# A change to a kernel

A Trainium2 kernel in raw Bass for eight cores. Each change is traced through the code before it is run; then its result is given, and at the end why.

## The inputs

From the reference program:

~~~python
kernel_name = 'mk_recurrent_d1_jaxref_1024_638c44'
def setup_inputs(seed: int = 0):
    np.random.seed(seed)
    _w = jnp.asarray
    def _L0_attn_setup():
        import jax, jax.numpy as jnp
        import numpy as np
        D_MODEL = 1024
        N_HEADS = 16
        def get_freqs(seq, n_dim):
            inv = 1.0 / 10000.0 ** (jnp.arange(0, n_dim, 2, dtype=jnp.float32) / n_dim)
            pos = jnp.arange(seq, dtype=jnp.float32)
            return pos[:, None] * inv[None, :]
        def rope(x, freq):
            xf = x.astype(jnp.float32)
            x1 = xf[..., 0::2]
            x2 = xf[..., 1::2]
            cos = jnp.cos(freq)[None, :, None, :]
            sin = jnp.sin(freq)[None, :, None, :]
            r1 = x1 * cos - x2 * sin
            r2 = x1 * sin + x2 * cos
            out = jnp.stack([r1, r2], axis=-1).reshape(x.shape)
            return out.astype(x.dtype)
        key = jax.random.key(seed)
        k1, k2, k3, k4, k5 = jax.random.split(key, 5)
        batch, seq = (2, 2048)
        x = jax.random.normal(k1, (batch, seq, D_MODEL), dtype=jnp.float16)
        scale = jnp.float16(0.02)
        qw = jax.random.normal(k2, (D_MODEL, D_MODEL), dtype=jnp.float16) * scale
        kw = jax.random.normal(k3, (D_MODEL, D_MODEL), dtype=jnp.float16) * scale
        vw = jax.random.normal(k4, (D_MODEL, D_MODEL), dtype=jnp.float16) * scale
        ow = jax.random.normal(k5, (D_MODEL, D_MODEL), dtype=jnp.float16) * scale
        return {'x': x, 'qw': qw, 'kw': kw, 'vw': vw, 'ow': ow}
    _L0_attn_in = _L0_attn_setup()
    def _L0_ffn_setup():
        import jax, jax.numpy as jnp
        import numpy as np
        K = 2
        key = jax.random.key(seed)
        k1, k2, k3, k4 = jax.random.split(key, 4)
        B, S, D, E, O = (4, 2048, 1024, 8, 1024)
        x = jax.random.normal(k1, (B, S, D), dtype=jnp.float32)
        Wg = jax.random.normal(k2, (E, D), dtype=jnp.float32) * 0.02
        We = jax.random.normal(k3, (E, O, D), dtype=jnp.float32) * (1.0 / np.sqrt(D))
        be = jax.random.normal(k4, (E, O), dtype=jnp.float32) * 0.01
        return {'x': x, 'Wg': Wg, 'We': We, 'be': be}
    _L0_ffn_in = _L0_ffn_setup()
    _d = {
        "L0_attn_x": _L0_attn_in["x"],
        "L0_attn_qw": _L0_attn_in["qw"],
        "L0_attn_kw": _L0_attn_in["kw"],
        "L0_attn_vw": _L0_attn_in["vw"],
        "L0_attn_ow": _L0_attn_in["ow"],
        "L0_ffn_Wg": _L0_ffn_in["Wg"],
        "L0_ffn_We": _L0_ffn_in["We"],
        "L0_ffn_be": _L0_ffn_in["be"],
    }
    _x0 = _d["L0_attn_x"]
    _d["L0_attn_x"] = jax.random.normal(jax.random.fold_in(jax.random.key(seed), 1), (16, 2048, 1024), dtype=_x0.dtype)
    del _x0
    return _d
~~~

## The kernel

This version passes the check below. Parts that the changes do not touch are left out, as marked.

~~~python
import contextlib
import numpy as np
import concourse.bass as bass
import concourse.mybir as mybir
from concourse.bass_utils import run_bass_kernel_spmd
F32 = mybir.dt.float32
F16 = mybir.dt.float16
I32 = mybir.dt.int32
ALU = mybir.AluOpType
AF = mybir.ActivationFunctionType
AX = mybir.AxisListType
NCORE = 8
D = 1024
S = 2048
NSEQ = 2
T = NSEQ * S
NT = T // 128
NTS = S // 128
NH = 16
HD = 64
NCH = 8
NE = 8
NQG = 4
NG = T // 512
NSLOT = T * 2 // 128 + NE - 1
NROW = NSLOT * 128
EPS16 = float(np.float16(1e-5))
NHP = NH // 2
VP = 192
XG = 4
NGRP = (NSLOT + XG - 1) // XG
SC = 1.0 / 32.0
YR = 8
GA = 5
POOL_ADDS = 28
FRONT_TO = 100
OUT_FROM = 270
RAW = 7
LAST_TILES = 4
MOE_LEAD = 2 * XG
LEAD_PAIRS = 14
LEAD_PART = 0.6
W_LATE = [2 * c + 1 for c in range(NCH)]
LATE_AT = {(i, 0, NCH - 1): x for i, x in enumerate((3, 5, 11, 13, 15))}
MOE_SPLIT = (NSLOT // XG - 1) * XG
QK = [(g, pr) for g in range(GA) for pr in range(8)]
for _lo in (0, 4):
    QK += [(g, pr) for g in range(GA, NG) for pr in range(_lo, _lo + 4)]
USE = [8 * i for i in range(GA)] + [8 * GA + 4 * i for i in range(6)]
USE_OF = [max(u for u in range(len(USE)) if USE[u] <= gp) for gp in range(64)]
USE_LAST = [(USE + [64])[u + 1] - 1 for u in range(len(USE))]
SCATTER = (list(range(8)) + list(range(14, 20)) + list(range(8, 14))
           + list(range(20, NT)))
GATE_ORDER = (0, 1, 2, 4, 5, 6, 3, 7)
TURNS = {}
GATES = {}
def _turn(slot, pos, t, gated=True):
    TURNS.setdefault((slot, pos), []).append((t, gated))
    if gated:
        nxt = (slot, pos + 1) if pos < 15 else (slot + 1, 0)
        GATES.setdefault(nxt, []).append(t)
for _i in range(4):
    _turn(0, 10 + _i, 4 + _i)
# ... lines 64 to 73 left out
SUMS = {(0, 10): 0, (0, 15): 1, (1, 5): 2, (1, 10): 3, (1, 15): 4, (2, 7): 5,
        (2, 11): 6}
SCALE = {(0, 8): (4, 5), (0, 9): (6, 7), (0, 14): (8, 9), (0, 15): (10, 11),
# ... lines 77 to 79 left out
PIECES = {}
# ... lines 81 to 84 left out
STAT_ORDER = (2, 4, 5, 6, 3, 7)
ROOT = {(0, 12): 2, (1, 1): 4, (1, 6): 5, (1, 11): 6, (2, 0): 3, (2, 5): 7}
RC = {t: t + 1 for t in range(4)}
# ... lines 88 to 90 left out
TURN_SEQ = [(t, True) for t in range(4)]
# ... lines 92 to 94 left out
SCALE_SEQ = [0, 1, 2, 3]
# ... lines 96 to 98 left out
SCALED = {t: i + 1 for i, t in enumerate(SCALE_SEQ)}
GATE_SEQ = [t for g in GATE_ORDER for t in range(4 * g, 4 * g + 4)]
def first_col(qg, kc):
    return max(0, kc - 4 * qg) * 128
VISITS = ([(hu, (0, 1, 2, 3)) for hu in range(NHP)]
          + [(hu, (0, 1, 2)) for hu in range(NHP, 2 * NHP)]
          + [(hu, (3,)) for hu in range(NHP, 2 * NHP)])
STEPS = []
UNITS = []
VLAST = []
for _v, (_hu, _qgs) in enumerate(VISITS):
    for _qg in _qgs:
        _u = len(UNITS)
        _n0 = len(STEPS)
        for _kc in range(4 * _qg + 4):
            STEPS.append((_u, _v, _hu, _qg, _kc))
        UNITS.append((_v, _hu, _qg, _n0, len(STEPS) - 1))
    VLAST.append(len(STEPS) - 1)
N = len(STEPS)
NI = N // 2
DIAG = {n: i for i, n in enumerate(
    n for n in range(N) if STEPS[n][4] >= 4 * STEPS[n][3])}
VFIRST = [0] + [n + 1 for n in VLAST[:-1]]
def make_plan():
    front = []
    for t in range(4 * (GA + 1), NT):
        front.append(("tr", (t,)))
    front += [("wm", (0,)), ("wm", (1,))]
    def v_atoms(g):
        return [("v", (t, half, c)) for t in range(4 * g, 4 * g + 4)
                for half in range(2) for c in range(NCH)]
    def qk_atoms(gps):
        return [("qk", (gp, ab, c)) for gp in gps for ab in range(2)
                for c in range(NCH)]
# ... lines 133 to 135 left out
    front += qk_atoms(range(8 * GA + 12, 64))
    front.append(("fdone", 0))
    def m_unit(j, half):
        return [("moe", (j, half, c)) for c in range(NCH)]
    def o_unit(j, half):
        return [("o", (j, half, c)) for c in range(NCH)]
# ... lines 142 to 144 left out
    moe += [m_unit(j, 0) for j in range(MOE_SPLIT, NSLOT)]
    moe.append([("half0", 0)])
    moe += [m_unit(j, 1) for j in range(MOE_SPLIT, NSLOT)]
    moe.append([("begin", 0)])
    outs = [o_unit(j, half) for j in range(NT) for half in range(2)]
    g_units = [("g", (j, half)) for j in range(NT) for half in range(2)]
# ... lines 151 to 156 left out
    def load(n):
        w = 512 - first_col(STEPS[n][3], STEPS[n][4])
        act = 2 * w * 0.00083 + 0.07
        pe = 3 * w * 0.00042 + 0.05
        return act, pe
    act, pe = [], []
    for i in range(NI):
        a0, p0 = load(2 * i)
        a1, p1 = load(2 * i + 1)
        tail = i >= 2 and STEPS[2 * i - 2][0] != STEPS[2 * i - 3][0]
        act.append(a0 + a1 + (1.7 if tail else 0.0))
        pe.append(p0 + p1)
    quota = [0.0] * NI
    def spread(lo_i, hi_i, n):
        lo, hi = 0.0, 20.0
        for _ in range(60):
            lam = (lo + hi) / 2
            got = sum(max(0.0, (lam * act[i] - pe[i]) / 0.216)
                      for i in range(lo_i, hi_i))
            lo, hi = (lam, hi) if got < n else (lo, lam)
        for i in range(lo_i, hi_i):
            quota[i] = max(0.0, (lo * act[i] - pe[i]) / 0.216)
# ... lines 179 to 201 left out
    def try_aload(i):
        nonlocal a_next
        while ("half0" in seen and a_next < NG
               and (a_next < 2 or o_done >= 4 * (a_next - 2) + 3)
               and tb_done >= lastu[a_next]):
            plan.append(("aload", a_next))
            a_at[a_next] = i
            a_next += 1
    def try_gather(i):
        nonlocal y_next
        while ("begin" in seen and y_next < NT
               and (y_next < YR or (o_done >= y_next - YR
                                    and f_next > min(y_next - YR, RAW - 1)))):
            plan.append(("gather", y_next))
            y_ok[y_next] = i + (8 + y_next if y_next < YR else 6)
            y_next += 1
    def put(i, atom):
        nonlocal o_done
        kind, j = atom
        plan.append((kind, j))
        if kind in ("half0", "begin"):
            seen[kind] = i
            try_aload(i)
            try_gather(i)
        if kind == "g" and j[1] == 1:
            gated.append([j[0], 0, i])
        if kind == "o" and j[1:] == (1, NCH - 1):
            o_done = j[0]
            try_aload(i)
            try_gather(i)
    def ready(unit, i):
        if unit[0][0] != "o":
            return True
        j = unit[0][1][0]
        if j // 4 not in a_at or a_at[j // 4] > i - 4:
            return False
        return j < RAW or (f_next >= RAW and zs_at.get(j, i) < i)
    def choose(i):
        nonlocal g_last
        a_g = (len(gated) < 4 and g_units
               and y_ok.get(g_units[0][1][0], i + 1) <= i)
        other = units and ready(units[0], i)
        if a_g and not (g_last and other):
            g_last = True
            return [g_units.pop(0)]
        g_last = False
        return units.pop(0) if other else None
    def act_ops(i, most):
        nonlocal f_next
        done = 0
        for x in list(gated):
            k, stage, at = x
            if stage == 3:
                if at < i:
                    plan.append(("zs", k))
                    zs_at[k] = i
                    gated.remove(x)
            elif at < i or stage > 0:
                while x[1] < 3 and done < most:
                    plan.append(("act", (k, x[1])))
                    x[1], x[2] = x[1] + 1, i
                    done += 1
        if f_next < RAW and zs_at.get(f_next, i) < i and o_done >= f_next:
            plan.append(("fin", f_next))
            f_next += 1
            try_gather(i)
    for i in range(NI + 1):
        if i < NI:
            plan.append(("S", i))
        if due_x is not None:
            plan.append(("tailx", due_x))
            due_x = None
        act_ops(i, 3 if len(gated) > 2 else 2)
        if i < NI:
            credit += quota[i]
        while credit >= 1.0 and (units or open_) and i < NI:
            if not open_:
                open_ = choose(i) or []
                if not open_:
                    break
            atom = open_.pop(0)
            put(i, atom)
            if atom[0] == "fdone":
# ... lines 285 to 288 left out
        if i < NI and 2 * i in DIAG:
            plan.append(("cau", i))
        if i >= 1:
            plan.append(("pv", i - 1))
            n1 = 2 * i - 1
            u, v = STEPS[n1][0], STEPS[n1][1]
            for (d, ub) in [x for x in due_b if x[0] <= i]:
                plan.append(("tailb", ub))
                tb_done = ub
            due_b = [x for x in due_b if x[0] > i]
            try_aload(i)
            if UNITS[u][4] == n1:
                plan.append(("taila", u))
                due_x = u
                due_b.append((i + 2, u))
                if VLAST[v] == n1 and v + 2 < len(VISITS):
                    plan.append(("load", v + 2))
    plan.append(("tailx", due_x))
    for (d, ub) in due_b:
        plan.append(("tailb", ub))
        tb_done = ub
    try_aload(NI)
    k = NI + 1
    while units or open_:
        open_ = open_ or choose(k) or []
        if not open_:
# ... lines 315 to 317 left out
            continue
        put(k, open_.pop(0))
    return plan
def unit_of(kind, j):
    if kind in ("v", "qk", "moe", "o"):
        return (kind, j[0], j[1])
    if kind in ("tr", "wm"):
        return (kind, j[0], 0)
    if kind == "g":
        return (kind, j[0], j[1])
    return None
PLAN = make_plan()
UID = {}
for _kind, _j in PLAN:
    _u = unit_of(_kind, _j)
    if _u is not None and _u not in UID:
        UID[_u] = len(UID)
MOE_N = {}
# ... lines 336 to 338 left out
def bank(*u):
    return UID[u] % 2, UID[u] // 2
def build_nc():
    nc = bass.Bass("TRN2", target_bir_lowering=False)
    x_h = nc.dram_tensor("x_c", [T, D], F16, kind="ExternalInput").ap()
    qw_h = nc.dram_tensor("qw", [D, D], F16, kind="ExternalInput").ap()
    kw_h = nc.dram_tensor("kw", [D, D], F16, kind="ExternalInput").ap()
    vw_h = nc.dram_tensor("vw", [D, D], F16, kind="ExternalInput").ap()
    ow_h = nc.dram_tensor("ow", [D, D], F16, kind="ExternalInput").ap()
    wg_h = nc.dram_tensor("wg", [NE, D], F32, kind="ExternalInput").ap()
    we_h = nc.dram_tensor("we", [16, 128, NE * 512], F32,
                          kind="ExternalInput").ap()
    be_h = nc.dram_tensor("be", [NE, D], F32, kind="ExternalInput").ap()
    rope_h = nc.dram_tensor("c_rope", [4, 128, 1536], F32,
                            kind="ExternalInput").ap()
    tri_h = nc.dram_tensor("c_tri", [128, 128], F16, kind="ExternalInput").ap()
    idn_h = nc.dram_tensor("c_idn", [128, 128], F16, kind="ExternalInput").ap()
    rc_h = nc.dram_tensor("c_rt", [128, 9 + NSLOT], F32,
                          kind="ExternalInput").ap()
    out_h = nc.dram_tensor("out_c", [T, D], F32, kind="ExternalOutput").ap()
    we16 = nc.dram_tensor("we16", [16, 128, NE * 512], F16,
                          kind="Internal").ap()
    q_sp = nc.dram_tensor("q_sp", [NSEQ, 4, 2, 128, S], F16,
                          kind="Internal").ap()
    k_sp = nc.dram_tensor("k_sp", [NSEQ, 4, 2, 128, S], F16,
                          kind="Internal").ap()
    v_sp = nc.dram_tensor("v_sp", [NSEQ, NHP, 128, NTS, VP], F16,
                          kind="Internal").ap()
    at_sp = nc.dram_tensor("at_sp", [NSEQ, D, S], F16, kind="Internal").ap()
    wmT_sp = nc.dram_tensor("wmT_sp", [NE, T], F16, kind="Internal").ap()
    xs_sp = nc.dram_tensor("xs_sp", [NROW, D], F16, kind="Internal").ap()
    y_sp = nc.dram_tensor("y_sp", [NROW, D], F32, kind="Internal").ap()
    ctx = contextlib.ExitStack()
    with ctx:
        sbt = lambda name, shape, dt: ctx.enter_context(
            nc.sbuf_tensor(name, shape, dt))[:]
        AR = sbt("AR", [128, 102400], F16)
        ar0 = nc.sbuf_base - 204800
        def c16(off, cols):
            return AR[:, off // 2:off // 2 + cols]
        def c32(off, cols):
            return AR[:, off // 2:off // 2 + 2 * cols].bitcast(F32)
# ... lines 381 to 420 left out
        aT = [c16(32768 + 8192 * i, 4096) for i in range(2)]
        xt = [c16(106496 + 2048 * i, 1024) for i in range(4)]
        ot = [c32(114688 + 4096 * i, 1024) for i in range(3)]
        wmT2 = c16(139264, T)[0:8, :]
        raw = ([c32(16384 + 4096 * i, 1024) for i in range(4)]
# ... lines 426 to 461 left out
        PA = ctx.enter_context(nc.psum_tensor("PA", [128, 1024], F32))[:]
        PB = ctx.enter_context(nc.psum_tensor("PB", [128, 1024], F32))[:]
        PV2 = ctx.enter_context(nc.psum_tensor("PV2", [128, 1024], F32))[:]
        PC6 = ctx.enter_context(nc.psum_tensor("PC6", [128, 512], F32))[:]
        PC7 = ctx.enter_context(nc.psum_tensor("PC7", [128, 512], F32))[:]
# ... lines 467 to 469 left out
        one = lambda n: ctx.enter_context(nc.semaphore(n))
# ... lines 471 to 493 left out
        sxs, sys_, sy = ring("sxs", 2), ring("sys", 4), ring("sy", YR)
        s_fin = one("s_fin")
        saT, sxt, so = ring("saT", 2), ring("sxt", 4), ring("so", 3)
        s_sc, s_ex, s_cau, s_pv, s_pve = (one("s_sc"), one("s_ex"),
                                          one("s_cau"), one("s_pv"),
                                          one("s_pve"))
        s_ln, s_rb, s_att = one("s_ln"), one("s_rb"), one("s_att")
        s_cmb, s_sig, s_zs, s_ot = (one("s_cmb"), ring("s_sig", 3),
                                    one("s_zs"), one("s_ot"))
        s_mm, s_ev = ring("s_mm", 2), ring("s_ev", 2)
        d3 = lambda a: a.rearrange("q (t e) -> q t e", e=8)
# ... lines 505 to 510 left out
        def xnT_of(t):
            g = t // 4
            b = 2 if g == 6 else (0 if g == 7 else g % 2)
            return xnT[b].rearrange("p (c n) -> p c n", c=NCH)[
                :, :, (t % 4) * 128:(t % 4 + 1) * 128]
        def lhs_of(t, c):
            g = t // 4
            b = 2 if g == 6 else (0 if g == 7 else g % 2)
            return xnT[b][:, c * 512 + (t % 4) * 128:
                          c * 512 + (t % 4 + 1) * 128]
        def rhs_of(g, c):
            b = 2 if g == 6 else (0 if g == 7 else g % 2)
            return xnT[b][:, c * 512:(c + 1) * 512]
        def ev(e, *u):
            b, k = bank(*u)
            e.wait_ge(s_ev[b], k + 1)
        def sync_prog(e):
# ... lines 528 to 569 left out
            for kind, j in PLAN:
# ... lines 571 to 619 left out
                elif kind == "half0":
# ... lines 621 to 624 left out
                    for t in range(4):
                        e.dma_start(xt[t][:, :], x_h[rows(t), :]
                                    ).then_inc(sxt[t], 16)
                elif ((kind == "o" and j[1:] == (1, NCH - 1)
                       and j[0] >= RAW) or kind == "fin"):
                    t = j if kind == "fin" else j[0]
                    e.wait_ge(s_ot, t + 1)
                    e.dma_start(out_h[rows(t), :], ot[t % 3][:, :]
                                ).then_inc(so[t % 3], 16)
                    if t + 4 < NT:
                        e.dma_start(xt[t % 4][:, :], x_h[rows(t + 4), :]
                                    ).then_inc(sxt[t % 4], 16)
            for i in range(3):
                e.wait_ge(so[i], 16 * ((NT - i + 2) // 3))
        def load_x(e, g):
            e.dma_start(
                xn[:, 4 * g * D:4 * (g + 1) * D].rearrange(
                    "p (t d) -> p t d", t=4),
                x_h[512 * g:512 * (g + 1), :].rearrange(
                    "(t p) d -> p t d", p=128)).then_inc(sxg[g], 16)
        def load_tab(e, u):
            if u >= 2:
                e.wait_ge(s_add, USE_LAST[u - 2] + 1)
            e.dma_start(tab[u % 2][:, :], rope_h[QK[USE[u]][0] % 4, :, :]
                        ).then_inc(stab[u % 2], 16)
        def store_v(e, g):
            s, tg = g // 4, g % 4
            e.dma_start(
                v_sp[s, :, :, 4 * tg:4 * tg + 4, :].rearrange(
                    "h p t w -> p h (t w)"),
                vt.rearrange("q (h w) -> q h w", h=NHP)).then_inc(svs, 16)
        def store_qk(e, gp):
            g, pr = QK[gp]
            s, tg, jj = g // 4, g % 4, pr % 4
            sp = q_sp if pr < 4 else k_sp
            e.wait_ge(s_add, gp + 1)
            e.dma_start(
                sp[s, jj, :, :, tg * 512:(tg + 1) * 512
                   ].rearrange("r p n -> p r n"),
                stg[gp % 3].rearrange("p (r n) -> p r n", r=2)
            ).then_inc(sst[gp % 3], 16)
# ... lines 666 to 682 left out
        def load_xs(e, g):
            n = min(XG * 128, NROW - g * XG * 128)
            r0 = g * XG * 128
            e.dma_start(
                xsT[g % 2].rearrange("k (c n) -> k c n", c=NCH)[:, :, 0:n],
                xs_sp[r0:r0 + n, :], transpose=True).then_inc(sxs[g % 2], 16)
        def load_a(e, gi):
            b, s, tg = gi % 2, gi // 4, gi % 4
            last = max(u for u, un in enumerate(UNITS)
                       if un[1] // NHP == s and un[2] == tg)
            for p in range(2):
                e.wait_ge(sat[p], 16 * len(range(p, last + 1, 2)))
            if gi >= 2:
                ev(e, "o", 4 * (gi - 2) + 3, 0)
                ev(e, "o", 4 * (gi - 2) + 3, 1)
            e.dma_start(aT[b].rearrange("k (c q) -> k c q", c=NCH),
                        at_sp[s, :, tg * 512:(tg + 1) * 512].rearrange(
                            "(c k) q -> k c q", k=128)
                        ).then_inc(saT[b], 16)
        def gpsimd_prog(e):
            e.memset(zer[:, :], 0.0).then_inc(s_zer)
            e.memset(vt5[:, :, :, 1, :], 1.0).then_inc(s_von)
            e.wait_ge(s_zer, 1)
            e.dma_start(be16s[0:8, :], be_h[:, :]).then_inc(sbe, 16)
            def pool_add(gp):
                r2 = rot[gp % 2]
                if gp >= 3:
                    e.wait_ge(sst[gp % 3], 16 * (gp // 3))
                e.tensor_add(stg[gp % 3][:, :], r2[:, 0:1024],
                             r2[:, 1024:2048]).then_inc(s_add)
            for gp in range(POOL_ADDS):
                e.wait_ge(s_rope, 2 * gp + 2)
                pool_add(gp)
                if gp == 2:
                    n = NSLOT - 64
                    e.dma_start(
                        xs_sp[64 * 128:NROW, :].rearrange(
                            "(i p) d -> p i d", p=128),
                        zer.unsqueeze(1).broadcast_to([128, n, D])
                    ).then_inc(szf, 16)
                if gp >= 4 and gp % 3 == 1:
                    x = W_LATE[(gp - 4) // 3]
                    e.dma_start(we16[x, :, :], we_h[x, :, :],
                                max_dma_last_dim=4096).then_inc(scast, 16)
            bound = e.to_reg(NROW - 1)
            def zero_tails():
                e.wait_ge(s_zix, 1)
                for x in range(NE):
                    e.indirect_dma_start(
                        out=xs_sp[:, :],
                        out_offset=bass.IndirectOffsetOnAxis(
                            ap=zidx[:, x:x + 1], axis=0),
                        in_=zer[:, :], in_offset=None,
                        bounds_check=bound, oob_is_err=False
                    ).then_inc(szt, 16)
            e.wait_ge(s_pos, 1)
            e.wait_ge(szf, 16)
            for k, t in enumerate(SCATTER):
                for pi in (pos1i, pos2i):
                    e.indirect_dma_start(
                        out=xs_sp[:, :],
                        out_offset=bass.IndirectOffsetOnAxis(
                            ap=pi[:, t:t + 1], axis=0),
                        in_=xtile(t), in_offset=None,
                        bounds_check=bound, oob_is_err=False
                    ).then_inc(ssc[k // 4], 16)
                if k == 7:
                    zero_tails()
            def cast_in(x):
                e.dma_start(wcol[x][:, :], we_h[x, :, :],
                            max_dma_last_dim=4096).then_inc(swe2, 16)
            def gather(t):
                r = t % YR
                if t >= YR:
                    u = t - YR
                    if u < RAW:
                        e.wait_ge(s_fin, u + 1)
                    else:
                        ev(e, "o", u, 0)
                        ev(e, "o", u, 1)
                for pi, yb in ((pos1i, y1b), (pos2i, y2b)):
                    e.indirect_dma_start(
                        out=yb[r][:, :], out_offset=None, in_=y_sp[:, :],
                        in_offset=bass.IndirectOffsetOnAxis(
                            ap=pi[:, t:t + 1], axis=0),
                        bounds_check=bound, oob_is_err=False
                    ).then_inc(sy[r], 16)
            def late_in(x):
                e.dma_start(wcol[x][:, :], we16[x, :, :]).then_inc(swe, 16)
            def residual(t):
                e.wait_ge(sxt[t % 4], 16 * (t // 4 + 1))
                e.tensor_add(ot[t % 3][:, :], ot[t % 3][:, :],
                             xt[t % 4][:, :]).then_inc(s_ot)
            for kind, j in PLAN:
                if kind == "qk" and j[1:] == (1, NCH - 1):
                    gp = j[0]
                    ev(e, "qk", gp, 0)
                    ev(e, "qk", gp, 1)
                    if gp == 8 * GA:
                        e.wait_ge(ssc[5], 128)
                        e.wait_ge(s_tev, len(TURN_SEQ))
                        cast_in(0)
                    elif gp == 8 * GA + 2:
                        e.wait_ge(ssc[6], 128)
                        ev(e, "tr", 26, 0)
                        ev(e, "tr", 27, 0)
                        cast_in(2)
                    elif gp == 8 * GA + 4:
                        e.wait_ge(ssc[7], 128)
                        ev(e, "tr", 30, 0)
                        ev(e, "tr", 31, 0)
                        cast_in(4)
                    elif gp == 8 * GA + 8:
                        ev(e, "v", 31, 0)
                        ev(e, "v", 31, 1)
                        cast_in(6)
                        cast_in(8)
                    elif gp == 8 * GA + 11:
                        e.wait_ge(svs, 16 * NG)
                        cast_in(10)
                        cast_in(12)
                        cast_in(14)
                    elif gp == 8 * GA + 15:
                        e.wait_ge(scast, 128)
                        late_in(7)
                    elif gp == 8 * GA + 19:
                        late_in(9)
                elif kind == "fdone":
                    e.wait_ge(s_add, 64)
                    for i in range(3):
                        e.wait_ge(sst[i], 16 * len(range(i, 64, 3)))
                    late_in(1)
                elif kind == "moe" and j in LATE_AT:
                    ev(e, "moe", j[0], 0)
                    late_in(LATE_AT[j])
                elif kind == "half0":
                    ev(e, "moe", NSLOT - 1, 0)
                    e.dma_start(owS.rearrange("k (c n) -> k c n", c=NCH),
                                ow_h.rearrange("(c k) n -> k c n", k=128)
                                ).then_inc(sow, 16)
                elif kind == "begin":
                    ev(e, "moe", NSLOT - 1, 1)
                    for i in range(4):
                        e.wait_ge(sys_[i], 16 * len(range(i, 2 * NSLOT, 4)))
                elif kind == "aload":
                    load_a(e, j)
                elif kind == "gather":
                    gather(j)
                elif kind == "fin":
                    e.wait_ge(s_fin, j + 1)
                    residual(j)
                elif (kind == "o" and j[1:] == (1, NCH - 1)
                        and j[0] >= RAW):
                    ev(e, "o", j[0], 0)
                    ev(e, "o", j[0], 1)
                    residual(j[0])
        def vector_prog(e):
            e.memset(ones16[:, :], 1.0).then_inc(s_one)
            nb = [0]
            def bn(ins):
                ins.then_inc(s_bn)
                nb[0] += 1
            def tile_stats(t):
                for h in range(2):
                    o = 12 * (t % 4) + 6 * h
                    bn(e.bn_stats(bst[:, o:o + 6],
                                  xtile(t)[:, 512 * h:512 * h + 512]))
            def centre(lo, hi):
                e.wait_ge(s_bn, nb[0])
                for t in range(lo, hi):
                    o = 12 * (t % 4)
                    bn(e.bn_aggr(mv[:, 2 * t:2 * t + 2], bst[:, o:o + 12]))
                e.wait_ge(s_bn, nb[0])
                bn(e.tensor_copy(mvh[:, 2 * lo:2 * hi], mv[:, 2 * lo:2 * hi]))
                e.wait_ge(s_bn, nb[0])
                mk = mvh.rearrange("p (t k) -> p k t", k=2)[:, :, lo:hi]
                bn(e.tensor_scalar(mneg[:, lo:hi], mk[:, 0, :], -1.0, None,
                                   op0=ALU.mult))
                e.tensor_scalar(s16[:, lo:hi], mk[:, 1, :], EPS16, None,
                                op0=ALU.add).then_inc(s_s16)
                e.wait_ge(s_bn, nb[0])
                for t in range(lo, hi):
                    e.tensor_scalar(xtile(t), xtile(t), mneg[:, t:t + 1],
                                    None, op0=ALU.add).then_inc(s_xc)
            def invert(lo, hi):
                e.wait_ge(s_sqr, RC[lo])
                e.reciprocal(rcp[:, lo:hi], r16[:, lo:hi]).then_inc(s_rc)
            def pieces():
                for g in STAT_ORDER:
                    e.wait_ge(sxg[g], 16)
                    for t in range(4 * g, 4 * g + 4):
                        tile_stats(t)
                        yield
                    centre(4 * g, 4 * g + 4)
                    yield
                    invert(4 * g, 4 * g + 4)
            def gate_sum(q):
                g = GATE_ORDER[q]
                e.wait_ge(s_gate, 4 * (q + 1))
                e.tensor_reduce(
                    lgall[:, 32 * g:32 * g + 32].rearrange(
                        "p (t e) -> p t e", e=8),
                    PC7[:, 0:96].rearrange("p (t s e) -> p t e s", t=4, s=3),
                    axis=AX.X, op=ALU.add).then_inc(s_gev)
            def turned_by(gp, ab, PG):
                src = PG.unsqueeze(1).broadcast_to([128, 2, 512])
                tb = tab[USE_OF[gp] % 2].rearrange("p (k n) -> p k n", k=3)
                ro = rot[gp % 2][:, 1024 * ab:1024 * ab + 1024].rearrange(
                    "p (k n) -> p k n", k=2)
                return e.tensor_mul(ro, src, tb[:, 1 - ab:3 - ab, :])
            def new_use(gp):
                u = USE_OF[gp]
                if gp == USE[u]:
                    e.wait_ge(stab[u % 2], 16 * (u // 2 + 1))
                if gp >= 2:
                    e.wait_ge(s_add, gp - 1)
            def rope_add(gp):
                if gp >= 3:
                    e.wait_ge(sst[gp % 3], 16 * (gp // 3))
                if gp == POOL_ADDS:
                    e.wait_ge(s_add, POOL_ADDS)
                e.tensor_add(stg[gp % 3][:, :], rot[gp % 2][:, 0:1024],
                             rot[gp % 2][:, 1024:2048]).then_inc(s_add)
            def rope(gp):
                PG = PA if gp % 2 == 0 else PB
                new_use(gp)
                for ab in range(2):
                    e.wait_ge(s_qk, 2 * gp + ab + 1)
                    turned_by(gp, ab, PG[:, 512 * ab:512 * ab + 512]
                              ).then_inc(s_rope)
                if gp - 1 >= POOL_ADDS:
                    e.wait_ge(s_rope, 2 * gp)
                    rope_add(gp - 1)
# ... lines 916 to 939 left out
            def done(ins):
                ins.then_inc(s_rv)
                nv[0] += 1
# ... lines 943 to 960 left out
            def choose():
                e.wait_ge(s_gev, NG)
                e.wait_ge(srt, 16)
                top(lgall[:, :], oh1, v1a, edt)
                e.wait_ge(s_rv, nv[0])
                done(e.scalar_tensor_tensor(
                    l2a[:, :], oh1, -1e30, lgall[:, :], op0=ALU.mult,
                    op1=ALU.add))
                top(l2a[:, :], oh2, v2a, dent)
                e.wait_ge(s_rv, nv[0])
                e.tensor_sub(dst[:, :], v2a[:, :], v1a[:, :])
                e.tensor_add(msk16[:, :], oh1, oh2).then_inc(s_msk)
# ... lines 973 to 1017 left out
                e.wait_ge(s_rv, nv[0])
                done(e.tensor_scalar(r8[5][:, :], r8[5][:, :], rtc[:, 8:9],
                                     None, op0=ALU.add))
                e.wait_ge(s_rv, nv[0])
                done(e.tensor_tensor(r8[7][:, :], r8[5][:, :], r8[6][:, :],
                                     op=ALU.is_ge))
                e.wait_ge(s_rv, nv[0])
                done(e.scalar_tensor_tensor(
                    r8[7][:, :], r8[7][:, :], 65536.0, r8[5][:, :],
                    op0=ALU.mult, op1=ALU.add))
                e.wait_ge(s_rv, nv[0])
                e.tensor_copy(zidx[:, :], r8[7][:, :]).then_inc(s_zix)
                done(e.tensor_tensor(
                    rte[0:1, :].rearrange("q (i e) -> q i e", e=8),
                    rtc[0:1, 9:9 + NSLOT].unsqueeze(2).broadcast_to(
                        [1, NSLOT, 8]),
                    tend[0:1, :].unsqueeze(1).broadcast_to([1, NSLOT, 8]),
                    op=ALU.is_ge))
                e.wait_ge(s_rv, nv[0])
                done(e.tensor_reduce(
                    rts[0:1, 0:NSLOT],
                    rte[0:1, :].rearrange("q (i e) -> q i e", e=8),
                    axis=AX.X, op=ALU.add))
                e.wait_ge(s_rv, nv[0])
                done(e.tensor_scalar(rts[0:1, 0:NSLOT], rts[0:1, 0:NSLOT],
                                     float(NE - 1), 512.0, op0=ALU.min,
                                     op1=ALU.mult))
                e.wait_ge(s_rv, nv[0])
                e.tensor_copy(eidx[0:1, 0:NSLOT], rts[0:1, 0:NSLOT]
                              ).then_inc(s_route)
            def weigh():
                e.wait_ge(s_edt, 1)
                e.tensor_scalar(dent[:, :], edt[:, :], 1.0, None, op0=ALU.add
                                ).then_inc(s_w)
                e.wait_ge(s_w, 1)
                e.reciprocal(w1t[:, :], dent[:, :]).then_inc(s_w)
                e.wait_ge(s_w, 2)
                e.tensor_mul(w2t[:, :], edt[:, :], w1t[:, :]).then_inc(s_w)
                e.tensor_copy(w116[:, :], w1t[:, :]).then_inc(s_w)
                e.wait_ge(s_w, 4)
                e.tensor_copy(w216[:, :], w2t[:, :]).then_inc(s_w)
                e.tensor_copy(w132[:, :], w116[:, :]).then_inc(s_w)
                e.wait_ge(s_w, 6)
                e.tensor_copy(w232[:, :], w216[:, :]).then_inc(s_w)
                e.tensor_tensor(d3(wm32[:, :]), d3(oh1), bc(w132[:, :]),
                                op=ALU.mult).then_inc(s_w)
                e.wait_ge(s_w, 8)
                e.tensor_tensor(d3(l2a[:, :]), d3(oh2), bc(w232[:, :]),
                                op=ALU.mult).then_inc(s_w)
                e.wait_ge(s_w, 9)
                e.tensor_add(wm16[:, :], wm32[:, :], l2a[:, :]
                             ).then_inc(s_wm)
            stat = pieces()
            for slot in range(GA):
                for p in range(16):
                    if p >= 8:
                        rope(8 * slot + p - 8)
                    if PIECES.get((slot, p)):
                        next(stat, None)
                    if (slot, p) in SUMS:
                        gate_sum(SUMS[(slot, p)])
                    if (slot, p) == (3, 1):
                        gate_sum(7)
                        choose()
                    elif (slot, p) == (3, 7):
                        place()
                    elif (slot, p) == (4, 1):
                        weigh()
            e.wait_ge(s_rope, 16 * GA)
            rope_add(8 * GA - 1)
            e.wait_ge(stri, 16)
            e.tensor_scalar(cap[:, :], tri[:, :], 65504.0, None,
                            op0=ALU.mult).then_inc(s_cap)
            for i in range(2, 4):
                e.wait_ge(ssc[i], 128)
            e.wait_ge(s_cap, 1)
            for kind, j in PLAN:
                if kind == "tr":
                    t = j[0]
                    b, k = bank("tr", t, 0)
                    e.wait_ge(s_mm[b], k + 1)
                    e.tensor_copy(xnT_of(t), (t6, t7)[b].rearrange(
                        "p (c n) -> p c n", c=NCH)).then_inc(s_ev[b])
                elif kind == "v" and j[2] == NCH - 1:
                    t, half = j[0], j[1]
                    b, k = bank("v", t, half)
                    if half == 0 and t % 4 == 0:
                        e.wait_ge(svs, 16 * (t // 4))
                    e.wait_ge(s_mm[b], k + 1)
                    e.tensor_copy(
                        vt5[:, 4 * half:4 * half + 4, t % 4, 0:3:2, :],
                        PCs[b].rearrange("q (h a d) -> q h a d", h=4, a=2)
                    ).then_inc(s_ev[b])
                elif kind == "qk" and j[2] == NCH - 1:
                    gp, ab = j[0], j[1]
                    b, k = bank("qk", gp, ab)
                    if ab == 0:
                        new_use(gp)
                    e.wait_ge(s_mm[b], k + 1)
                    turned_by(gp, ab, PCs[b]).then_inc(s_ev[b])
                    if ab == 1:
                        ev(e, "qk", gp, 0)
                        ev(e, "qk", gp, 1)
                        rope_add(gp)
                elif kind == "wm":
                    hf = j[0]
                    b, k = bank("wm", hf, 0)
                    e.wait_ge(s_mm[b], k + 1)
                    e.tensor_copy(wmTs[:, 128 * hf:128 * hf + 128],
                                  (t6, t7)[b][:, 0:128]).then_inc(s_ev[b])
                elif kind == "taila":
                    ua, last = j % 2, UNITS[j][4]
                    e.wait_ge(s_pv, last + 1)
                    if j >= 2:
                        e.wait_ge(s_att, j - 1)
                    e.tensor_copy(at2[ua][0:64, :], PV2[0:64, 0:512])
                    e.tensor_copy(at2[ua][64:128, :], PV2[64:128, 512:1024]
                                  ).then_inc(s_pve)
                elif kind == "tailb":
                    ua = j % 2
                    e.wait_ge(s_pve, j + 1)
                    e.wait_ge(s_rb, j + 1)
                    if j >= 2:
                        e.wait_ge(sat[ua], 16 * (j // 2))
                    e.tensor_mul(att[ua][:, :], at2[ua][:, :], rb[:, :]
                                 ).then_inc(s_att)
                elif kind == "cau":
                    for n in (2 * j, 2 * j + 1):
                        w0 = first_col(STEPS[n][3], STEPS[n][4])
                        e.wait_ge(s_ex, n + 1)
                        eb = pair(expb[n % 4], w0, w0 + 128)
                        e.tensor_tensor(
                            eb, eb, cap.unsqueeze(1).broadcast_to(
                                [128, 2, 128]), op=ALU.min).then_inc(s_cau)
                elif kind == "moe" and j[2] == NCH - 1:
                    t, half = j[0], j[1]
                    b, k = bank("moe", t, half)
                    n = MOE_N[(t, half)]
                    if n == 0:
                        e.wait_ge(s_add, 64)
                    if n >= 4:
                        e.wait_ge(sys_[n % 4], 16 * (n // 4))
                    e.wait_ge(s_mm[b], k + 1)
                    e.tensor_copy(ysb[n % 4][:, :], PCs[b][:, :]
                                  ).then_inc(s_ev[b])
                elif kind == "g":
                    t, half = j
                    b, k = bank("g", t, half)
                    r = t % YR
                    hs = slice(half * 512, half * 512 + 512)
                    if half == 0:
                        e.wait_ge(sy[r], 32 * (t // YR + 1))
                    e.wait_ge(s_mm[b], k + 1)
                    e.scalar_tensor_tensor(
                        y1b[r][:, hs], y1b[r][:, hs], w132[:, t:t + 1],
                        PCs[b][:, :], op0=ALU.mult, op1=ALU.add
                    ).then_inc(s_ev[b])
                    if half == 1:
                        ev(e, "g", t, 0)
                        ev(e, "g", t, 1)
                        e.scalar_tensor_tensor(
                            y1b[r][:, :], y2b[r][:, :], w232[:, t:t + 1],
                            y1b[r][:, :], op0=ALU.mult, op1=ALU.add
                        ).then_inc(s_cmb)
                elif kind == "zs":
                    r = j % YR
                    e.wait_ge(s_sig[2], j + 1)
                    e.tensor_mul(y1b[r][:, :], y1b[r][:, :], y2b[r][:, :]
                                 ).then_inc(s_zs)
                elif kind == "o" and j[2] == NCH - 1:
                    t, half = j[0], j[1]
                    b, k = bank("o", t, half)
                    hs = slice(half * 512, half * 512 + 512)
                    if t < RAW:
                        e.wait_ge(s_mm[b], k + 1)
                        e.tensor_copy(raw[t][:, hs], PCs[b][:, :]
                                      ).then_inc(s_ev[b])
                        continue
                    if half == 0:
                        e.wait_ge(s_zs, t + 1)
                        e.wait_ge(so[t % 3], 16 * (t // 3))
                    e.wait_ge(s_mm[b], k + 1)
                    e.tensor_mul(ot[t % 3][:, hs], PCs[b][:, :],
                                 y1b[t % YR][:, hs]).then_inc(s_ev[b])
                elif kind == "fin":
                    e.wait_ge(s_zs, j + 1)
                    ev(e, "o", j, 0)
                    ev(e, "o", j, 1)
                    if j >= 3:
                        e.wait_ge(so[j % 3], 16 * (j // 3))
                    e.tensor_mul(ot[j % 3][:, :], raw[j][:, :],
                                 y1b[j][:, :]).then_inc(s_fin)
        def scalar_prog(e):
            XC = {t: i + 1 for i, t in enumerate(
                list(range(8)) + [t for g in STAT_ORDER
                                  for t in range(4 * g, 4 * g + 4)])}
            def root(lo, hi):
                e.wait_ge(s_s16, RC[lo])
                e.activation(r16[:, lo:hi], s16[:, lo:hi], AF.Sqrt
                             ).then_inc(s_sqr)
            def scale(t):
                e.wait_ge(s_xc, XC[t])
                e.wait_ge(s_rc, RC[t])
                e.activation(xtile(t), xtile(t), AF.Copy,
                             scale=rcp[:, t:t + 1]).then_inc(s_xn)
            ti = [0]
            def turned():
                t, gated = TURN_SEQ[ti[0]]
                ti[0] += 1
                e.wait_ge(s_tp, ti[0])
                src = t6.rearrange("p (c n) -> p c n", c=NCH)
                if t < 16 or not gated:
                    e.copy(xnT_of(t), src).then_inc(s_tev)
                else:
                    e.copy(pgb.rearrange("p (c n) -> p c n", c=NCH), src
                           ).then_inc(s_tev)
            def v_out(i):
                g, tt, half = i // 8, (i // 2) % 4, i % 2
                e.wait_ge(s_v, i + 1)
                if i == 0:
                    e.wait_ge(s_von, 1)
                if g >= 1 and i % 8 == 0:
                    e.wait_ge(svs, 16 * g)
                e.copy(vt5[:, 4 * half:4 * half + 4, tt, 0:3:2, :],
                       PV2[:, 512 * half:512 * half + 512].rearrange(
                           "q (h a d) -> q h a d", h=4, a=2)
                       ).then_inc(s_vev)
            e.wait_ge(s_one, 1)
            e.activation(warm[:, :], ones16[:, 0:4], AF.Sqrt)
            root(0, 1)
            scale(0)
            root(1, 2)
            turned()
            scale(1)
            root(2, 3)
            turned()
            v_out(0)
            v_out(1)
            scale(2)
            root(3, 4)
            turned()
            v_out(2)
            v_out(3)
            scale(3)
            turned()
            for i in range(4, 8):
                v_out(i)
            root(4, 8)
            e.wait_ge(s_wgp, 1)
            e.copy(wgT[:, :], t7[:, 0:192]).then_inc(s_wgt)
            for slot in range(GA):
                for p in range(16):
                    if p < 8 and slot > 0:
                        v_out(8 * slot + p)
                    for _ in TURNS.get((slot, p), []):
                        turned()
                    if (slot, p) in ROOT:
                        g = ROOT[(slot, p)]
                        root(4 * g, 4 * g + 4)
                    for t in SCALE.get((slot, p), ()):
                        scale(t)
                    if (slot, p) == (3, 8):
                        e.wait_ge(s_msk, 1)
                        e.activation(edt[:, :], dst[:, :], AF.Exp
                                     ).then_inc(s_edt)
            e.wait_ge(ssc[2], 128)
            for kind, j in PLAN:
                if kind == "S":
                    for n in (2 * j, 2 * j + 1):
                        u, v, hu, qg, kc = STEPS[n]
                        w0 = first_col(qg, kc)
                        PS = PA if n % 2 == 0 else PB
# ... lines 1290 to 1326 left out
        def tensor_prog(e):
            ti = [0]
            turn_no = {}
            def turn():
                t, gated = TURN_SEQ[ti[0]]
                ti[0] += 1
                turn_no[(t, gated)] = ti[0]
                e.wait_ge(s_xn, SCALED[t])
                if ti[0] >= 2:
                    e.wait_ge(s_tev, ti[0] - 1)
                for c in range(NCH):
                    mi = e.transpose(t6[:, c * 128:(c + 1) * 128],
                                     xtile(t)[:, c * 128:(c + 1) * 128],
                                     idn[:, :])
                mi.then_inc(s_tp)
# ... lines 1342 to 1355 left out
            def v_half(t, half):
                if t >= 1:
                    e.wait_ge(s_vev, 2 * t + half - 1)
                for c in range(NCH):
                    mi = e.matmul(
                        PV2[:, 512 * half:512 * half + 512], lhs_of(t, c),
                        vwS[:, c * D + 512 * half:c * D + 512 * half + 512],
                        start=(c == 0), stop=(c == NCH - 1))
                mi.then_inc(s_v)
            def qk_mm(gp, ab, c, out):
                g, pr = QK[gp]
                W = qwS if pr < 4 else kwS
                col = (2 * (pr % 4) + ab) * 128
                return e.matmul(
                    out, W[:, c * D + col:c * D + col + 128], rhs_of(g, c),
                    start=(c == 0), stop=(c == NCH - 1))
# ... lines 1372 to 1393 left out
            for slot in range(GA):
                for p in range(16):
                    if p < 8 and slot > 0:
                        v_half(4 * slot + p // 2, p % 2)
                    elif p >= 8:
# ... lines 1399 to 1404 left out
                        PG = PA if gp % 2 == 0 else PB
# ... lines 1406 to 1435 left out
            def unit(kind, a, half):
                b, k = bank(kind, a, half)
                if k > 0:
                    e.wait_ge(s_ev[b], k)
                elif b == 0:
                    e.wait_ge(s_tev, len(TURN_SEQ))
                else:
                    e.wait_ge(s_zix, 1)
                return b
            reg = rv = None
            for kind, j in PLAN:
                if kind == "S":
# ... lines 1448 to 1452 left out
                    for n in (2 * j, 2 * j + 1):
                        kc = STEPS[n][4]
                        w0 = first_col(qg, kc)
                        PS = PA if n % 2 == 0 else PB
# ... lines 1457 to 1468 left out
                        mi.then_inc(s_sc)
                elif kind == "pv":
                    for n in (2 * j, 2 * j + 1):
                        u, v, hu, qg, kc = STEPS[n]
# ... lines 1473 to 1595 left out
_CACHE = {}
def _constants():
# ... lines 1598 to 1601 left out
    fr = np.tile(inv, 4)[:, None] * pos[None, :]
# ... lines 1603 to 1614 left out
def kernel(L0_attn_x, L0_attn_qw, L0_attn_kw, L0_attn_vw, L0_attn_ow,
# ... lines 1616 to 1625 left out
    def split(w):
        return np.ascontiguousarray(
            w.reshape(D, 4, 4, 32, 2).transpose(0, 1, 4, 2, 3)).reshape(D, D)
# ... lines 1629 to 1634 left out
    for i in range(NCORE):
        in_maps.append({
            "x_c": np.ascontiguousarray(
                x[2 * i:2 * i + 2].reshape(T, D)),
# ... lines 1639 to 1645 left out
    return out.reshape(16, S, D).astype(np.float32, copy=False)
~~~

## The check

Each version is built for the chip and then run in the instruction-level simulator with its race detector on. The run must end, and the outputs must be finite and agree with the reference within bounds. A version can fail by a data race, a semaphore race, a deadlock, NaN or inf, wrong values, a read of memory that it has not written, or a refusal by the build. The simulator fills memory that was never written with NaN and refuses most reads of bytes that still belong to an earlier tile.

## Change 1, to the kernel above

~~~diff
--- before.py
+++ after.py
@@ -769,10 +769,6 @@
                     ).then_inc(sy[r], 16)
             def late_in(x):
                 e.dma_start(wcol[x][:, :], we16[x, :, :]).then_inc(swe, 16)
-            def residual(t):
-                e.wait_ge(sxt[t % 4], 16 * (t // 4 + 1))
-                e.tensor_add(ot[t % 3][:, :], ot[t % 3][:, :],
-                             xt[t % 4][:, :]).then_inc(s_ot)
             for kind, j in PLAN:
                 if kind == "qk" and j[1:] == (1, NCH - 1):
                     gp = j[0]
@@ -828,14 +824,6 @@
                     load_a(e, j)
                 elif kind == "gather":
                     gather(j)
-                elif kind == "fin":
-                    e.wait_ge(s_fin, j + 1)
-                    residual(j)
-                elif (kind == "o" and j[1:] == (1, NCH - 1)
-                        and j[0] >= RAW):
-                    ev(e, "o", j[0], 0)
-                    ev(e, "o", j[0], 1)
-                    residual(j[0])
         def vector_prog(e):
             e.memset(ones16[:, :], 1.0).then_inc(s_one)
             nb = [0]
@@ -1091,7 +1079,17 @@
             for i in range(2, 4):
                 e.wait_ge(ssc[i], 128)
             e.wait_ge(s_cap, 1)
+            def residual(t):
+                if t >= RAW:
+                    ev(e, "o", t, 0)
+                    ev(e, "o", t, 1)
+                e.wait_ge(sxt[t % 4], 16 * (t // 4 + 1))
+                e.tensor_add(ot[t % 3][:, :], ot[t % 3][:, :],
+                             xt[t % 4][:, :]).then_inc(s_ot)
+            owed = []
             for kind, j in PLAN:
+                if owed and kind in ("pv", "zs", "fin", "S"):
+                    residual(owed.pop(0))
                 if kind == "tr":
                     t = j[0]
                     b, k = bank("tr", t, 0)
@@ -1199,6 +1197,10 @@
                     e.wait_ge(s_mm[b], k + 1)
                     e.tensor_mul(ot[t % 3][:, hs], PCs[b][:, :],
                                  y1b[t % YR][:, hs]).then_inc(s_ev[b])
+                    if half == 1:
+                        owed.append(t)
+                    elif owed:
+                        residual(owed.pop(0))
                 elif kind == "fin":
                     e.wait_ge(s_zs, j + 1)
                     ev(e, "o", j, 0)
@@ -1207,6 +1209,10 @@
                         e.wait_ge(so[j % 3], 16 * (j // 3))
                     e.tensor_mul(ot[j % 3][:, :], raw[j][:, :],
                                  y1b[j][:, :]).then_inc(s_fin)
+                    e.wait_ge(s_fin, j + 1)
+                    residual(j)
+            if owed:
+                residual(owed.pop(0))
         def scalar_prog(e):
             XC = {t: i + 1 for i, t in enumerate(
                 list(range(8)) + [t for g in STAT_ORDER
~~~

### Trace

1. Hunks in order.
   - Hunk 1 deletes `residual` from `gpsimd_prog` (`sxt` wait, add of `xt[t % 4]` into `ot[t % 3]`, `s_ot`).
   - Hunk 2 deletes the Pool branches for `fin` (wait `s_fin`) and for the last `o` atom of t >= RAW (two `ev` waits).
   - Hunk 3 adds `residual` to `vector_prog`, a list `owed`, and a flush at `pv`, `zs`, `fin`, `S`.
   - Hunk 4, in the `o` branch, appends at half 1 and flushes at half 0.
   - Hunk 5, in `fin`, adds the `s_fin` wait and `residual(j)`, and a final flush after the loop.

2. Names and operands. `residual` uses `ev`, `sxt`, `ot`, `xt`, `s_ot`, all from `build_nc`, and `e` of `vector_prog`. It is defined before the PLAN loop. `ot` is float32 and `xt` float16, both 128 partitions by 1024 in SBUF starting at partition 0. The Trainium skill (VectorE page) warns of inputs that start in different quadrants; these start in the same one. No new bytes are allocated.

3. Is `s_ot` still incremented once per tile, in tile order? Sync does `e.wait_ge(s_ot, t + 1)`, which is exact only in order.
   - Tiles 0 to 6: each `fin` runs `residual(j)` on the spot, and `act_ops` emits `fin` with `f_next` rising, giving counts 1 to 7.
   - Tile 7: `ready` requires `f_next >= RAW` for an `o` unit with j >= RAW, so `o(7)` follows `fin(6)`. It is appended at half 1 and gives 8.
   - Tile 20: `o(20,1)` appends 20. The list is emptied by a `pv`, `zs` or `S`, or at the latest by `o(21,0)`, so 21 cannot be appended before 20 leaves.
   - Tile 31: no later `o` exists. A later flush kind or `if owed` after the loop runs it, giving 32.
   The list never holds more than one item, so popping a single one is enough.

4. Could the `continue` for t < RAW strand an item? Those iterations precede every append, since an `o` for t >= RAW needs all seven `fin` entries first, and `fin(6)` needs `o_done >= 6`. No item exists then.

5. Does the add read both halves of `ot` after they land? The Trainium skill's VectorE page states that its pipeline drain does not make a same-engine read after write safe without a semaphore. For t >= RAW the two multiplies each do `then_inc(s_ev[b])`, and `residual` first does `ev(e, "o", t, 0)` and `ev(e, "o", t, 1)`, that is `s_ev[b] >= k + 1` for each half's unit. For t < RAW the full-width multiply increments `s_fin` and the next line waits `s_fin >= j + 1`. Both paths are fenced. When `residual(t)` runs after `o(t+1,0)`, that multiply writes another `ot` slot, for example tile 8 in slot 2 and tile 7 in slot 1.

6. Who owns `ot` before the overwrite? Tile 7 uses slot 1 and waits `so[1] >= 16 * 2`, met by stores of tiles 1 and 4. Tile 31 also uses slot 1 and waits 160, the ten stores of 1, 4, ..., 28. `fin(3)` waits `so[0] >= 16`. Each store is issued only after `s_ot >= t + 1`, so it sees the residual's result. At `o(t+1,0)` the awaited store is of tile t - 2, whose residual already ran; tile t, still owed there, is not needed. No circle there.

7. Is `xt` ordered? First loads are at `half0`, four tiles with 16 each on `sxt[0..3]`. Tile 0 waits `sxt[0] >= 16`, tile 7 waits `sxt[3] >= 32`, tile 31 waits `sxt[3] >= 128`. The reload of t + 4 into `xt[t % 4]` is issued by sync after `s_ot >= t + 1`, the completion of the Vector read of tile t. A later increment of the same `sxt` cannot be in flight before the earlier wait passed, so the counts cannot be met by mixed increments. The slot accesses are closed.

8. Can delaying the residual hang sync? Sync stops at its `o(t,1)` entry until `s_ot >= t + 1`, while Vector may go through other entries before the flush. What lies between?
   - In one iteration, remaining atoms, then `cau`, then `pv`, which flushes. `taila` and `tailb` come after `pv`, so the `sat` wait of `tailb` is not between.
   - `cau(i)` waits `s_ex`, fed by the score step `S(i)`, earlier in PLAN; visit loads appear in PLAN after an earlier `pv`, before this point.
   - `g` waits `sy` and `s_mm`. The gather is on Pool and waits `s_fin` or `ev` of `o` for t - 8, both already incremented by Vector without the residual.
   - The first `pv` or `S` runs the residual, which then needs only `s_ev` done by Vector itself and an `sxt` load issued four tiles earlier.
   After the attention loop, only `act`, `zs`, `fin`, `g`, `o` and Pool entries remain; `o(t+1,0)` waits `s_zs >= t + 2`, produced by the Vector's own `zs`, before which a flush happens, and PE and scalar take no `s_ot` in the printed lines. Some of the sync and PE lines are left out, partly; the printed ones show `s_ot` waited on only by the store. No cycle appears.

9. For `fin(4)`: does Vector's new wait block itself? `sxt[0] >= 32` needs sync's reload of tile 4, issued at sync's `fin(0)` after `s_ot >= 1`. `residual(0)` ran inside Vector's `fin(0)`. The load follows without help from later Vector work.

10. What did Pool lose with the removed waits? It no longer stops at `fin` and `o`.
   - `gather(t)` writes `y1b` and `y2b` of slot t % 8. For t = 8 it still waits `s_fin >= 1`; the `fin` multiply was the last read of `y1b[0]`, and `zs(0)`, waited on by `fin`, the last of `y2b[0]`. For t = 15 it still waits `ev` of both halves of `o(7)`, and the second multiply reads `y1b[7]` last.
   - `load_a(gi)` for gi >= 2 keeps `ev` on the last `o` of group gi - 2, so `aT[b]` is not overwritten under PE; for gi of 0 and 1 nothing removed preceded it.
   - The residual never touches `y1b`, `y2b` or `aT`, so no protection came from it alone.

11. PSUM and values: the residual reads no PSUM, and the multiplies are unchanged. The sum is the same elementwise add in the Vector's fp32 arithmetic, and for the same tiles.

12. Weighing. The riskiest new access is the deferred Vector read and write of `ot[t % 3]`, with `xt[t % 4]`, after another tile's multiply. It is closed by the two `ev` lines, the `sxt` wait and sync's `s_ot >= t + 1` before store and reload. The deferral's danger of a hang is closed by the flush at `pv` before any `tailb`, and at `zs` and `o` half 0. No fault is left; the forecast is a pass, with a small remainder for the unprinted lines.

Verdict before the run: it passes the check (chance of passing: 92 in 100).

### Result

The version passed the check. It also gave the right result on a Trainium2 chip.

## Why change 1 passed

A near version failed with a data race:

~~~text
RaceCondition: Single-core race (core 0)
READ(AR) without proper synchronization with prior op WRITE(AR) which is DVE instruction #1185, but this READ is only synchronized with DVE instructions through #1184. The current op is SDMA packets on HWDGE queue of SP (qSPDynamicHW) engines 0,1,2,3,4,5,6,7,8,9,10,11,12,13,14,15 (#585 on engine 0).
Prior Instruction I-2844 : DVE TensorTensor out=[dt.float32@AR_set+29696:[[51200, 128], [1, 1024]]] in=[dt.float32@AR_set+29696:[[51200, 128], [1, 1024]], dt.float16@AR_set+56320:[[102400, 128], [1, 1024]]] op=AluOpType.add  update:S[s_ot]++1
[cut]
~~~

From that version to this one:

~~~diff
--- before.py
+++ after.py
@@ -1090,5 +1090,5 @@
             for kind, j in PLAN:
                 if owed and kind in ("pv", "zs", "fin", "S"):
-                    residual(owed.pop())
+                    residual(owed.pop(0))
                 if kind == "tr":
                     t = j[0]
@@ -1200,4 +1200,6 @@
                     if half == 1:
                         owed.append(t)
+                    elif owed:
+                        residual(owed.pop(0))
                 elif kind == "fin":
                     e.wait_ge(s_zs, j + 1)
@@ -1211,5 +1213,5 @@
                     residual(j)
             if owed:
-                residual(owed.pop())
+                residual(owed.pop(0))
         def scalar_prog(e):
             XC = {t: i + 1 for i, t in enumerate(
~~~

Sync stores a tile after `e.wait_ge(s_ot, t + 1)`. That count names no tile, so it proves tile t's add has finished only if the adds increment `s_ot` in tile order. This rule comes from the code.

The deferred list is where that could most easily have broken. The change keeps order with `elif owed: residual(owed.pop(0))` at half 0 of the next `o` unit: tile t leaves before tile t + 1 is appended, so the list never holds two items. `pop(0)` also takes the oldest first.

The near version lacked that flush and used `owed.pop()`, which takes the newest. With t and t + 1 both owed, `residual(t + 1)` ran first and raised `s_ot` to t + 1. The store of tile t could then start while `residual(t)` had not run.

The message fits. Its write is an add into float32 offset 29696, byte 118784, which is `ot[1]`, from float16 offset 56320, byte 112640, which is `xt[3]`. Slots 1 and 3 leave tile 7, 19 or 31. Tile 31 is excluded because its store needs all 32 counts. The SP read is synchronized only through DVE #1184, one instruction before the add #1185; #1184 is likely the younger tile's add, and the read likely the store.

The trace in hindsight. The forecast was right. Step 3 decided it: `o(21,0)` empties the list before tile 21 is appended, so `s_ot` counts tiles in order. Step 5 closed the read after write with the `s_ev` and `s_fin` waits, and step 8 the hang.

Step 8 has a false statement: after the attention loop "only `act`, `zs`, `fin`, `g`, `o` and Pool entries remain". The planner also appends `("tailx", due_x)` and the remaining `tailb` entries there. It does no harm, because the last iteration puts no atoms and its `pv` flushes first. Its clause about `zs`, "before which a flush happens", also claims too much: `zs(t+1)` can stand in PLAN before `o(t,1)`, and then it does not flush tile t. Two tiles could be owed at once in the near version only because no flush entry stood between them. This too does no harm, since `s_zs` has then already been raised by Vector and the flush at `o(t+1,0)` runs tile t.

Step 8 rests partly on left-out sync, scalar and PE lines. The simulator pass settles the doubt about a hang there, and the separate chip run gave the right result.

To carry over. When work that increments a counting semaphore is deferred into a list, check that items leave in the order the waiter counts them, and whether two can be held at once.
